# A change to a kernel

A Trainium2 kernel in raw Bass. Each change is traced through the code before it is run; then its result is given, and at the end why.

## The inputs

From the reference program:

~~~python
kernel_name = 'mk_pixart_resid_d1_seqx_r2_b1ee68'
~~~

The reference program's inputs, by name, type and shape:

~~~text
x: float32 [4, 1024, 512]
ctx_1024: float32 [4, 64, 512]
condB_tau: float32 [4]
fside_BxS2_0: float32 [4, 64]
L0_xcond_Wq: float32 [512, 512]
L0_xcond_bq: float32 [512]
L0_xcond_Wk: float32 [512, 512]
L0_xcond_bk: float32 [512]
L0_xcond_Wv: float32 [512, 512]
L0_xcond_bv: float32 [512]
L0_xcond_Wo: float32 [512, 512]
L0_xcond_bo: float32 [512]
L0_ffn_gate_w: float32 [8, 512]
L0_ffn_up_w: float32 [8, 512, 512]
L0_ffn_up_b: float32 [8, 512]
L0_ffn_down_w: float32 [8, 512, 512]
L0_ffn_down_b: float32 [8, 512]
L0_ffn_sh_up_w: float32 [512, 512]
L0_ffn_sh_up_b: float32 [512]
L0_ffn_sh_down_w: float32 [512, 512]
L0_ffn_sh_down_b: float32 [512]
~~~

## The kernel

This version passes the check below. Parts that the changes do not touch are left out, as marked.

~~~python
from contextlib import ExitStack
import numpy as np
import concourse.bass as bass
from concourse import mybir
F32 = mybir.dt.float32
F16 = mybir.dt.float16
BF16 = mybir.dt.bfloat16
I32 = mybir.dt.int32
ALU = mybir.AluOpType
ACT = mybir.ActivationFunctionType
AX = mybir.AxisListType
P = 128
B, S, D, H, SK = 4, 1024, 512, 16, 64
DK = D // H
KB = D // P
TOKENS = B * S
TILES = TOKENS // P
TB = S // P
PAIRS = H // 2
QUADS = H // 4
VW = 2 * DK + 2
E = 8
PLACES = E + 1
# ... lines 24 to 26 left out
WSCALE = 16.0
EPS = 1e-5
# ... lines 29 to 32 left out
HI, LO = 0, 1
PRODUCTS = ((HI, HI), (HI, LO), (LO, HI))
def build_program(nc, x, ctxT, tau, delta, wqT, wkT, wvT, woT, bq, bk, bv, bo,
                  gateT, ffn_w, up_b, down_b, out, stop_after=None):
    ctx = ExitStack()
    with ctx:
        def sb(name, shape, dt=F32):
            return ctx.enter_context(nc.sbuf_tensor(name, shape, dt))
        def sem(name):
            return ctx.enter_context(nc.semaphore(name))
# ... lines 43 to 47 left out
        ARENA = 51620
        arena = sb("arena", [P, ARENA])
        small = sb("small", [P, 1300])
        cuts = {"small": 0}
# ... lines 52 to 56 left out
        def keep(words, dt=F32):
            return cut(small, "small", words, dt)
# ... lines 59 to 61 left out
        upb = keep(PLACES * KB)
# ... lines 63 to 66 left out
        gate = keep(2 * KB * E // 2, F16).rearrange("p (h k e) -> p h k e", h=2, k=KB)
        tau_k = keep(B)
        bq_c = keep(KB)
        bk_c = keep(KB)
        upb_raw = keep(PLACES * KB)
        stat1 = keep(2 * 6).rearrange("p (i c) -> p i c", i=2)
        mv1 = keep(2 * 2).rearrange("p (i c) -> p i c", i=2)
# ... lines 74 to 81 stand in the diff
        rstd2 = keep(1)
        rowmax = keep(2 * H).rearrange("p (i h) -> p i h", i=2)
        rden = keep(H)
        ones3 = keep(P // 2, BF16)[0:3, :]
        cuts["att"] = ATT0
        def att(words, dt=F32):
            return cut(arena, "att", words, dt)
        wq = att(KB * D, F16).rearrange("p (h k n) -> p h k n", h=2, k=KB)
        wo = att(KB * D, F16).rearrange("p (h k n) -> p h k n", h=2, k=KB)
        kblk = att(B * QUADS * 4 * SK).rearrange("p (b g n) -> p b g n", b=B, g=QUADS)
        vblk = att(3 * B * PAIRS * VW // 2, BF16).rearrange("p (s b r n) -> p s b r n", s=3, b=B, r=PAIRS)
        delta3 = att(B * SK // 2, BF16)[0:3, :].rearrange("p (b n) -> p b n", b=B)
        bo_b = att(D)
        xT = att(2 * KB * S // 2, F16).rearrange("p (h k t) -> p h k t", h=2, k=KB)
        qT = att(2 * KB * 4 * P).rearrange("p (i k t) -> p i k t", i=2, k=KB)
# ... lines 97 to 104 stand in the diff
        ohl = att(D, F16).rearrange("p (h n) -> p h n", h=2)
        oT = att(D, F16).rearrange("p (h k t) -> p h k t", h=2, k=KB)
        xrow = att(2 * XROW).rearrange("p (i n) -> p i n", i=2)
        xn2 = att(D)
        nT = att(D, F16).rearrange("p (h k t) -> p h k t", h=2, k=KB)
        wstage = att(2 * D).rearrange("p (i n) -> p i n", i=2)
        assert cuts["att"] <= ARENA, cuts["att"]
        cuts["pro"] = 0
        def pro(words, dt=F32):
            return cut(arena, "pro", words, dt)
        wk_f = pro(KB * D).rearrange("p (k n) -> p k n", k=KB)
        wv_f = pro(KB * D).rearrange("p (k n) -> p k n", k=KB)
        wq_f = pro(KB * D).rearrange("p (k n) -> p k n", k=KB)
        wo_f = pro(KB * D).rearrange("p (k n) -> p k n", k=KB)
        gate_f = pro(KB * E).rearrange("p (k e) -> p k e", k=KB)
        ctx_f = pro(KB * B * SK).rearrange("p (k b n) -> p k b n", k=KB, b=B)
        ctx_2 = pro(KB * B * 2 * SK).rearrange("p (k b d n) -> p k b d n", k=KB, b=B, d=2)
        k_f = pro(KB * B * SK).rearrange("p (k b n) -> p k b n", k=KB, b=B)
        v_f = pro(B * D).rearrange("p (b r n) -> p b r n", b=B, r=PAIRS)
        bv_b = pro(D)
        tau_b = pro(B)
# ... lines 126 to 131 stand in the diff
            return cut(arena, "ffn", words, dt)
        downb = ffn(PLACES * D).rearrange("p (e n) -> p e n", e=PLACES)
        NROW = 3
        RBUF = ROW + TOPK
        NSLOT = 6
        slots0 = cuts["ffn"]
# ... lines 138 to 156 left out
        psum = ctx.enter_context(nc.psum_tensor("psum", [P, 8, 512], F32))
# ... lines 158 to 161 left out
        gate_ps = psum[:, 4, VW:VW + E]
        turn_ps = psum[:, 6, :]
        turn16_ps = turn_ps.bitcast(F16).rearrange("p (h k t) -> p h k t", h=2, k=KB)
        proj_ps = psum[:, 7, :]
        eturn16_ps = [psum[:, 0 + i, :].bitcast(F16).rearrange("p (h k t) -> p h k t", h=2, k=KB) for i in range(2)]
        up_ps = [psum[:, 2 + i, :] for i in range(2)]
        down_ps = [psum[:, 4 + i, :] for i in range(2)]
# ... lines 169 to 181 stand in the diff
        ln1_guess, ln1_steps, ln2_guess, ln2_steps, ln1_log, ln2_log = (
            sem("ln1_guess"), sem("ln1_steps"), sem("ln2_guess"), sem("ln2_steps"), sem("ln1_log"), sem("ln2_log"))
        xhi_done, xlo_done, xturn_done, xT_ready = sem("xhi_done"), sem("xlo_done"), sem("xturn_done"), sem("xT_ready")
        q_mm, q_ready = sem("q_mm"), sem("q_ready")
        scores_done, max_done, sub_done, exp_done, plo_done = (
            sem("scores_done"), sem("max_done"), sem("sub_done"), sem("exp_done"), sem("plo_done"))
        pturn_done, pT_ready, att_done, rden_done, norm_done = (
            sem("pturn_done"), sem("pT_ready"), sem("att_done"), sem("rden_done"), sem("norm_done"))
        ohi_done, olo_done, oturn_done, oT_ready, proj_done = (
            sem("ohi_done"), sem("olo_done"), sem("oturn_done"), sem("oT_ready"), sem("proj_done"))
        xres_loaded = s2("xres_loaded")
        xres_biased, x1_done, ln2_stats, ln2_mv, ln2_rstd, ln2_done = (
            sem("xres_biased"), sem("x1_done"), sem("ln2_stats"), sem("ln2_mv"), sem("ln2_rstd"), sem("ln2_done"))
        nhi_done, nlo_done, nturn_done, nT_ready, gate_done, logits_ready = (
            sem("nhi_done"), sem("nlo_done"), sem("nturn_done"), sem("nT_ready"), sem("gate_done"), sem("logits_ready"))
        xrow_stored = s2("xrow_stored")
        wstage_loaded = s2("wstage_loaded")
        wst_hi, wst_split = sem("wst_hi"), sem("wst_split")
        passed = sem("passed")
        def settled(eng):
            eng.sem_inc(passed, 1)
        def tiled(b, c):
            return b * TB + c
# ... lines 205 to 221 left out
        def split_products(eng, dst, lhs, rhs):
            n = 0
            for k in range(KB):
                for a, c in PRODUCTS:
                    last = eng.matmul(dst, lhs(a, k), rhs(c, k), start=(n == 0), stop=(n == 3 * KB - 1))
                    n += 1
            return last
        def bcast_rows(ap, n):
            return ap.rearrange("(o n) -> o n", o=1).to_broadcast([n, ap.shape[0]])
# ... lines 231 to 255 stand in the diff
                            sp.wait_ge(x1_done, tiled(b, t))
                            sp.dma_start(xres[:, (t + 1) % 2, :],
                                         x[bass.ds(tiled(b, t + 1), 1)].rearrange("o p n -> p (o n)")
                                         ).then_inc(xres_loaded[(t + 1) % 2], 16)
                            sp.wait_ge(wst_split, tiled(b, t))
                            c = (t + 1) % TB
                            sp.dma_start(wstage[:, (t + 1) % 2, :],
# ... lines 263 to 269 stand in the diff
                            sp.dma_start(xrows[bass.ds(tiled(b, t - 1), 1)].rearrange("o p n -> p (o n)"),
                                         xrow[:, (t - 1) % 2, :]).then_inc(xrow_stored[(t - 1) % 2], 16)
                batches(sp, batch)
# ... lines 273 to 276 left out
            def _(act):
                def guess(i, count, mv, root, mv_done, log_done, done):
                    act.wait_ge(mv_done, count)
                    y = root[:, i, 0:1]
                    act.activation(y, mv, ACT.Ln, bias=eps_c).then_inc(log_done, 1)
                    act.wait_ge(log_done, count)
                    act.activation(y, y, ACT.Exp, scale=-0.5).then_inc(done, 1)
                def guess_1(i, count):
                    guess(i, count, mv1[:, i, 1:2], root1, ln1_mv, ln1_log, ln1_guess)
# ... lines 286 to 288 left out
                act.dma_start(tau_b, bcast_rows(tau, P)).then_inc(small_loaded, 16)
                act.dma_start(delta_f[0:3, :], bcast_rows(delta, 3)).then_inc(small_loaded, 16)
                act.dma_start(bq_c, bq).then_inc(small_loaded, 16)
                act.dma_start(bk_c, bk).then_inc(small_loaded, 16)
                act.dma_start(upb_raw, up_b).then_inc(small_loaded, 16)
                act.dma_start(gate_f, gateT.rearrange("(k p) e -> p k e", p=P)).then_inc(small_loaded, 16)
                act.dma_start(bv_b, bcast_rows(bv, P)).then_inc(small_loaded, 16)
# ... lines 296 to 312 stand in the diff
                        act.wait_ge(q_mm, q_count)
                    c = m % TB
                    act.activation(xT[:, :, :, c * P:(c + 1) * P], turn16_ps, ACT.Copy).then_inc(xT_ready, 1)
                def q_out(q, count, s_count=None):
# ... lines 317 to 319 left out
                    act.activation(qT[:, (q // KB) % 2, q % KB, :], proj_ps, ACT.Identity,
                                   bias=bq_c[:, q % KB:q % KB + 1], scale=1.0 / WSCALE).then_inc(q_ready, 1)
                def exps(i, count, pt_count=None):
                    act.wait_ge(sub_done, count)
                    if pt_count is not None:
# ... lines 325 to 344 stand in the diff
                for q in range(KB + 1):
                    q_out(q, q + 1)
                exps(0, 1)
                act.wait_ge(vblk_ready, B)
# ... lines 349 to 357 stand in the diff
                            act.wait_ge(att_done, tiled(b, t))
                            act.activation(pT, probT_ps, ACT.Copy).then_inc(pT_ready, 1)
                        if there(first, last, t - 2):
                            act.wait_ge(nturn_done, tiled(b, t - 1))
                            act.activation(nT, turn16_ps, ACT.Copy).then_inc(nT_ready, 1)
# ... lines 363 to 368 left out
                        if there(first, last, t):
                            act.wait_ge(wstage_loaded[t % 2], b * 64 + 16 * (t // 2 + 1))
                            w = weights[:, bass.ds(b, 1), t // KB, HI, t % KB, :].rearrange("p o n -> p (o n)")
                            act.activation(w, wstage[:, t % 2, :], ACT.Copy, scale=WSCALE).then_inc(wst_hi, 1)
                        q = t + KB + 1
                        if there(first, last, q):
                            q_out(q, tiled(b, q + 1), tiled(b, 4 * (q // KB) - 4))
                        if there(first, last, t - 1):
# ... lines 377 to 384 stand in the diff
                        if there(first, last, t - 2):
# ... lines 386 to 392 stand in the diff
            def _(pool):
                pool.memset(ident, 0.0).then_inc(id0, 1)
                pool.wait_ge(id0, 1)
                pool.affine_select(out=ident, in_=ident, compare_op=ALU.not_equal, fill=1.0, base=0,
                                   pattern=[[-1, P]], channel_multiplier=1).then_inc(id_ready, 1)
                pool.iota(zero_row[:, D:D + 1].bitcast(I32), pattern=[[0, 1]], base=TOKENS,
# ... lines 399 to 424 stand in the diff
                            pool.tensor_tensor(xres[:, t % 2, :], xres[:, t % 2, :], bo_b, ALU.add
                                               ).then_inc(xres_biased, 1)
                        if there(first, last, t + 1):
                            p_lo((t + 1) % 2, tiled(b, t + 2))
                        if there(first, last, t - 1):
# ... lines 430 to 436 stand in the diff
            def _(dve):
                dve.memset(zero_row[:, 0:D], 0.0).then_inc(consts_ready, 1)
                dve.memset(zero_row[:, D + 1:], 0.0).then_inc(consts_ready, 1)
                dve.memset(ones3, 1.0).then_inc(consts_ready, 1)
                dve.memset(eps_c, EPS).then_inc(consts_ready, 1)
# ... lines 442 to 448 stand in the diff
                    y, u = root[:, i, 0:1], root[:, i, 1:2]
                    dve.wait_ge(guess_done, count)
                    dve.scalar_tensor_tensor(out=u, in0=var, scalar=EPS, in1=y, op0=ALU.add, op1=ALU.mult
                                             ).then_inc(steps_done, 1)
                    dve.wait_ge(steps_done, count * 2 - 1)
                    dve.tensor_scalar(u, u, y, -0.5, ALU.mult, ALU.mult).then_inc(steps_done, 1)
# ... lines 455 to 468 stand in the diff
                    dve.tensor_reduce(rowmax[:, i, :], s3, AX.X, ALU.max).then_inc(max_done, 1)
                    dve.wait_ge(max_done, count)
                    if lo_count is not None:
                        dve.wait_ge(plo_done, lo_count)
# ... lines 473 to 495 stand in the diff
                    step(dve.tensor_copy(delta_p[0:3], delta_f[0:3]))
                    step(dve.tensor_tensor(delta_f[0:3], delta_f[0:3], delta_p[0:3], ALU.subtract))
                    if i == 0:
                        step(dve.tensor_scalar(delta_s[0:3], delta_p[0:3], ident[0:3, 0:1], None, ALU.mult))
                    else:
                        step(dve.scalar_tensor_tensor(out=delta_s[0:3], in0=delta_p[0:3],
# ... lines 502 to 518 stand in the diff
                        ins = dve.tensor_tensor(
                            v_f[r, b, :, c], psum[r, 2 + b % 2, :].rearrange("p (r n) -> p r n", r=PAIRS)[:, :, c],
                            bv_b[r].rearrange("p (r n) -> p r n", r=PAIRS)[:, :, c], ALU.add)
                        if j == 1:
                            ins.then_inc(v_read, 1)
                    dve.wait_ge(v_read, b + 1)
                    for i in range(3):
                        ins = dve.tensor_copy(vblk[:, i, b, :, 0:2 * DK], v_f[:, b])
                        if i < 2:
# ... lines 528 to 541 stand in the diff
                        if there(first, last, t - 1):
                            i = (t - 1) % 2
# ... lines 544 to 547 left out
                            dve.scalar_tensor_tensor(out=x1, in0=proj_ps, scalar=1.0 / WSCALE, in1=xres[:, i, :],
                                                     op0=ALU.mult, op1=ALU.add).then_inc(x1_done, 1)
                            dve.wait_ge(x1_done, tiled(b, t))
                            dve.bn_stats(stat2, x1).then_inc(ln2_stats, 1)
                            dve.wait_ge(ln2_stats, tiled(b, t))
                            settled(dve)
                            dve.bn_aggr(mv2, stat2).then_inc(ln2_mv, 1)
                        if there(first, last, t):
                            dve.wait_ge(att_done, tiled(b, t + 1))
                            dve.reciprocal(rden.rearrange("p (r j) -> p r j", r=PAIRS),
                                           att_ps[:, :, 2 * DK:VW]).then_inc(rden_done, 1)
                            dve.wait_ge(rden_done, tiled(b, t + 1))
                            dve.tensor_tensor(att_o.rearrange("p (r j n) -> p r j n", r=PAIRS, j=2),
                                              att_ps[:, :, 0:2 * DK].rearrange("p r (j n) -> p r j n", j=2),
                                              rden.rearrange("p (r j) -> p r j", r=PAIRS).unsqueeze(3)
                                              .to_broadcast([P, PAIRS, 2, DK]), ALU.mult).then_inc(norm_done, 1)
                            dve.wait_ge(norm_done, tiled(b, t + 1))
                            dve.wait_ge(oturn_done, tiled(b, t))
                            dve.tensor_copy(ohl[:, HI, :], att_o).then_inc(ohi_done, 1)
                            dve.wait_ge(ohi_done, tiled(b, t + 1))
                            dve.tensor_tensor(ohl[:, LO, :], att_o, ohl[:, HI, :], ALU.subtract).then_inc(olo_done, 1)
                        if there(first, last, t - 1):
                            newton(rstd2, tiled(b, t), mv2[:, 1:2], root2, 0, ln2_guess, ln2_steps, ln2_rstd)
                            dve.wait_ge(ln2_rstd, tiled(b, t))
# ... lines 572 to 588 stand in the diff
                def scores(b, col, qi):
                    for a in range(2):
                        bank = scores_ps[:, a * 512:(a + 1) * 512]
                        for j in range(2):
                            g = 2 * a + j
                            pe.matmul(bank[:, j * 256:(j + 1) * 256], qT[:, qi, g, col:col + P],
                                      kblk[:, bass.ds(b, 1), g, :].rearrange("p o n -> p (o n)"),
# ... lines 596 to 599 left out
                def x_turn(m, count):
                    pe.wait_ge(xlo_done, count(1))
                    transposes(pe, turn16_ps, xhl[:, m % 2], KB).then_inc(xturn_done, 1)
                def project_q(q):
                    half = (q // KB) % 2
                    split_products(pe, proj_ps,
                                   lambda part, k: wq[:, part, k, (q % KB) * P:(q % KB + 1) * P],
# ... lines 607 to 633 stand in the diff
                        pe.wait_ge(q_ready, q)
                    project_q(q)
                pe.wait_ge(q_ready, KB)
                pe.wait_ge(kblk_ready, QUADS)
                pe.wait_ge(delta_ready, 1)
                pe.wait_ge(k_read, QUADS)
                scores(0, 0, 0)
# ... lines 641 to 646 stand in the diff
                            pe.wait_ge(plo_done, tiled(b, t + 1))
                            pe.wait_ge(pT_ready, tiled(b, t))
# ... lines 649 to 654 left out
                        if there(first, last, t - 1):
                            pe.wait_ge(oT_ready, tiled(b, t))
                            pe.wait_ge(q_ready, tiled(b, min(t + KB + 1, TB) if last else t + KB + 1))
                            split_products(pe, proj_ps, lambda part, k: oT[:, part, k, :],
                                           lambda part, k: wo[:, part, k, :]).then_inc(proj_done, 1)
# ... lines 660 to 690 left out
                        if there(first, last, t - 2):
                            pe.wait_ge(nT_ready, tiled(b, t - 1))
                            split_products(pe, gate_ps, lambda part, k: nT[:, part, k, :],
                                           lambda part, k: gate[:, part, k, :]).then_inc(gate_done, 1)
# ... lines 695 to 702 left out
        consts2, iotas_ready, picked, prefix_done, softmax_sub, softmax_exp, routed = (
            sem("consts2"), sem("iotas_ready"), sem("picked"), sem("prefix_done"), sem("softmax_sub"),
            sem("softmax_exp"), sem("routed"))
        pads_placed, pads_scattered = sem("pads_placed"), sem("pads_scattered")
        route_step, downb_loaded = sem("route_step"), sem("downb_loaded")
# ... lines 708 to 713 left out
        before = rt(1, P, F16).rearrange("p a c -> p (a c)")
# ... lines 715 to 717 left out
        first, second, places_f = rt(), rt(), rt()
# ... lines 719 to 724 left out
        used, count = used_count[:, 0, :], used_count[:, 1, :]
# ... lines 726 to 733 left out
        def stage_sems(tag):
            names = ("turned", "eT_ready", "up_done", "biased", "silu_done", "hhi_done", "hidden_split",
                     "down_done", "bias_ready", "y_done")
            return [sem(f"{tag}_{n}") for n in names]
# ... lines 738 to 757 left out
        def split_hidden(dve, j, silu_done, hhi_done, hidden_split, count):
            dve.wait_ge(silu_done, count)
            dve.tensor_copy(hhl[:, j, HI, :], hid).then_inc(hhi_done, 1)
            dve.wait_ge(hhi_done, count)
            dve.tensor_tensor(hhl[:, j, LO, :], hid, hhl[:, j, HI, :], ALU.subtract).then_inc(hidden_split, 1)
        TI = 6
        row_loaded = [sem(f"row_loaded{i}") for i in range(NROW)]
        x1_loaded = [sem(f"x1_loaded{i}") for i in range(NROW)]
        scattered = [sem(f"scattered{i}") for i in range(NROW)]
        (turned, eT_ready, up_done, biased, silu_done, hhi_done, hidden_split, down_done, x1_biased,
         y_done) = stage_sems("shared")
        meta_copied = sem("meta_copied")
        y_stored = s2("y_stored")
        estage_loaded = s2("estage_loaded")
        est_scaled, est_split = sem("est_scaled"), sem("est_split")
        CHUNKS = [[0, 1], [2], [3], [4, 5], [6], [7], [], []]
        NBODY2 = PLACES - EARLY
        with nc.Block() as block:
# ... lines 776 to 816 left out
            def _(act):
                def turned_out(i, count, up_count=None):
# ... lines 819 to 821 left out
                    act.activation(eT[:, i % 2], eturn16_ps[i % 2], ACT.Copy).then_inc(eT_ready, 1)
                def silu(i, count, split_count=None):
# ... lines 824 to 826 left out
                    act.activation(hid, pre[:, i % 2, :], ACT.Silu, scale=1.0 / WSCALE).then_inc(silu_done, 1)
# ... lines 828 to 830 left out
                act.activation(shifted, shifted, ACT.Exp).then_inc(softmax_exp, 1)
                silu(0, 1)
                def body(b, last):
                    for t in range(TI + 2 * last):
# ... lines 835 to 838 left out
                        for j in CHUNKS[t]:
# ... lines 840 to 842 left out
                            act.activation(estage[:, j % 2, :], estage[:, j % 2, :], ACT.Copy,
                                           scale=WSCALE).then_inc(est_scaled, 1)
                bodies(act, NBODY2, body)
            @block.gpsimd
            def _(pool):
# ... lines 848 to 877 left out
                def body(b, last):
                    tiles = TI + 2 * last
                    for t in range(tiles):
# ... lines 881 to 891 left out
                        for j in CHUNKS[t]:
# ... lines 893 to 895 left out
                            pool.tensor_tensor(w[LO], estage[:, j % 2, :], w[HI], ALU.subtract).then_inc(est_split, 1)
# ... lines 897 to 901 left out
            def _(dve):
                def bias(i, count, silu_count=None):
# ... lines 904 to 911 left out
                def step(instruction):
                    nonlocal steps
                    steps += 1
                    instruction.then_inc(route_step, 1)
                    dve.wait_ge(route_step, steps)
# ... lines 917 to 923 left out
                dve.tensor_tensor(shifted, logits, over_experts(top), ALU.subtract).then_inc(softmax_sub, 1)
# ... lines 925 to 938 left out
                dve.tensor_tensor(picks16, first, second, ALU.add).then_inc(picked, 1)
# ... lines 940 to 950 left out
                src = totals
                for n, shift in enumerate((1, 2, 4, 8, 16)):
                    dst = sums[n % 2]
                    step(dve.tensor_tensor(dst[:, shift:], src[:, shift:], src[:, :-shift], ALU.add))
                    step(dve.tensor_copy(dst[:, :shift], src[:, :shift]))
                    src = dst
# ... lines 957 to 961 left out
                for n, shift in enumerate((1, 2, 4)):
                    dst = ends[n % 2]
# ... lines 964 to 979 left out
                dve.tensor_scalar(slot_place, slot_sum, 1.0, float(E), ALU.add, ALU.min).then_inc(routed, 1)
# ... lines 981 to 985 left out
                dve.tensor_tensor(pad_pos, pad_sum, pad_f, ALU.add).then_inc(pads_placed, 1)
# ... lines 987 to 1003 left out
            def _(pe):
# ... lines 1005 to 1015 left out
                pe.matmul(psum[:, 7, 0:TILES * E], ones_m, flat, start=True, stop=True).then_inc(prefix_done, 1)
# ... lines 1017 to 1031 left out
        slot_loaded = [sem(f"slot_loaded{i}") for i in range(NSLOT)]
# ... lines 1033 to 1040 left out
        with nc.Block() as block:
# ... lines 1042 to 1057 left out
            def _(act):
                def turned_out(i, count, up_count=None):
# ... lines 1060 to 1062 left out
                    act.activation(eT[:, i % 2], eturn16_ps[i % 2], ACT.Copy).then_inc(eT_ready, 1)
                def silu(i, count, split_count=None):
# ... lines 1065 to 1067 left out
                    act.activation(hid, pre[:, i % 2, :], ACT.Silu, scale=1.0 / WSCALE).then_inc(silu_done, 1)
# ... lines 1069 to 1071 left out
                def body(b, last):
                    for t in range(slots_of(last)):
# ... lines 1074 to 1081 left out
                        act.activation(wbias, downb[:, bass.ds(place, 1), :].rearrange("p o n -> p (o n)"), ACT.Copy,
                                       scale=slots[:, t, bass.ds(D + place, 1)]).then_inc(bias_weighted, 1)
                bodies(act, BODIES, body)
            @block.gpsimd
            def _(pool):
                def body(b, last):
                    for t in range(slots_of(last)):
# ... lines 1089 to 1091 left out
                        pool.indirect_dma_start(
# ... lines 1093 to 1095 left out
                            in_=yout[:, t % 2, :], in_offset=None, compute_op=ALU.add).then_inc(added[t % 2], 16)
# ... lines 1097 to 1100 left out
            def _(dve):
                def bias(i, n, count, silu_count=None):
# ... lines 1103 to 1112 left out
                def body(b, last):
                    for t in range(slots_of(last)):
# ... lines 1115 to 1123 left out
                        dve.scalar_tensor_tensor(out=yout[:, t % 2, :], in0=down_ps[t % 2],
                                                 scalar=slots[:, t, bass.ds(D + E + place, 1)],
                                                 in1=wbias, op0=ALU.mult, op1=ALU.add).then_inc(y_done, 1)
# ... lines 1127 to 1186 left out
~~~

## The check

Each version is built for the chip and then run in the instruction-level simulator with its race detector on. The run must end, and the outputs must be finite and agree with the reference within bounds. A version can fail by a data race, a semaphore race, a deadlock, NaN or inf, wrong values, a read of memory that it has not written, or a refusal by the build. The simulator fills memory that was never written with NaN and refuses most reads of bytes that still belong to an earlier tile.

## Change 1, to the kernel above

~~~diff
--- before.py
+++ after.py
@@ -74,8 +74,6 @@
         rstd1 = keep(2)
         root1 = keep(2 * 2).rearrange("p (i c) -> p i c", i=2)
         root2 = keep(2).rearrange("p (i c) -> p i c", i=1)
-        var1 = keep(2)
-        var2 = keep(1)
         eps_c = keep(1)
         stat2 = keep(6)
         mv2 = keep(2)
@@ -97,8 +95,10 @@
         xin = att(2 * D).rearrange("p (i n) -> p i n", i=2)
         xn1 = att(2 * D).rearrange("p (i n) -> p i n", i=2)
         xhl = att(2 * D, F16).rearrange("p (i h n) -> p i h n", i=2, h=2)
+        x_first = arena[:, cuts["att"]:cuts["att"] + TB * D].rearrange("p (t n) -> p t n", t=TB)
         prob = att(2 * H * SK).rearrange("p (i n) -> p i n", i=2)
         phl = att(2 * H * SK, F16).rearrange("p (i h n) -> p i h n", i=2, h=2)
+        assert TB * D <= 4 * H * SK
         pT = att(H * SK, F16).rearrange("p (h r t) -> p h r t", h=2, r=PAIRS)
         xres = att(2 * D).rearrange("p (i n) -> p i n", i=2)
         att_o = att(D)
@@ -126,6 +126,11 @@
         delta_f = pro(B * SK)
         delta_p = pro(B * SK // 2, BF16)
         delta_s = pro(B * SK)
+        HALF = TB // 2
+        FIRST = TB + 1
+        stat0 = pro(FIRST * 6).rearrange("p (t c) -> p t c", t=FIRST)
+        mv0 = pro(FIRST * 2).rearrange("p (t c) -> p t c", t=FIRST)
+        root0 = pro(3 * FIRST).rearrange("p (c t) -> p c t", c=3)
         assert cuts["pro"] <= ATT0
         cuts["ffn"] = FFN0
         def ffn(words, dt=F32):
@@ -169,13 +174,18 @@
         def s2(name):
             return [sem(f"{name}0"), sem(f"{name}1")]
         id0, id_ready, consts_ready = sem("id0"), sem("id_ready"), sem("consts_ready")
+        v_loaded = sem("v_loaded")
         kv_loaded, q_loaded, misc_loaded, small_loaded, o_loaded = (
             sem("kv_loaded"), sem("q_loaded"), sem("misc_loaded"), sem("small_loaded"), sem("o_loaded"))
         ctx2_ready, k_mm, k_read, kblk_ready, v_mm, v_read = (
             sem("ctx2_ready"), sem("k_mm"), sem("k_read"), sem("kblk_ready"), sem("v_mm"), sem("v_read"))
-        vblk_ready, pro_dve, pro_act, w_scaled, w_split, tau_ready, delta_ready, pro_pe = (
-            sem("vblk_ready"), sem("pro_dve"), sem("pro_act"), sem("w_scaled"), sem("w_split"),
-            sem("tau_ready"), sem("delta_ready"), sem("pro_pe"))
+        vblk_ready, pro_dve, w_scaled, w_hi_ready, w_split, tau_ready, delta_ready, cleared = (
+            sem("vblk_ready"), sem("pro_dve"), sem("w_scaled"), sem("w_hi_ready"), sem("w_split"),
+            sem("tau_ready"), sem("delta_ready"), sem("cleared"))
+        first_loaded = s2("first_loaded")
+        first_stats, first_mv, first_log, first_guess, first_steps, first_rstd = (
+            sem("first_stats"), sem("first_mv"), sem("first_log"), sem("first_guess"), sem("first_steps"),
+            sem("first_rstd"))
         trash_zeroed = sem("trash_zeroed")
         xin_loaded = s2("xin_loaded")
         ln1_stats, ln1_mv, ln1_rstd, ln1_done = sem("ln1_stats"), sem("ln1_mv"), sem("ln1_rstd"), sem("ln1_done")
@@ -231,25 +241,26 @@
         with nc.Block() as block:
             @block.sync
             def _(sp):
-                sp.dma_start(xin[:, 0, :], x[0]).then_inc(xin_loaded[0], 16)
-                sp.dma_start(xin[:, 1, :], x[1]).then_inc(xin_loaded[1], 16)
-                sp.dma_start(wq_f, wqT.rearrange("(k p) n -> p k n", p=P)).then_inc(q_loaded, 16)
+                sp.dma_start(x_first[:, 0:HALF, :], x[0:HALF].rearrange("t p n -> p t n")).then_inc(first_loaded[0], 16)
                 sp.dma_start(ctx_f, ctxT.rearrange("(k p) (b n) -> p k b n", p=P, b=B)).then_inc(kv_loaded, 16)
                 sp.dma_start(wk_f, wkT.rearrange("(k p) n -> p k n", p=P)).then_inc(kv_loaded, 16)
-                sp.dma_start(wv_f, wvT.rearrange("(k p) n -> p k n", p=P)).then_inc(kv_loaded, 16)
+                sp.dma_start(x_first[:, HALF:, :], x[HALF:TB].rearrange("t p n -> p t n")).then_inc(first_loaded[1], 16)
+                sp.dma_start(xin[:, 0, :], x[TB]).then_inc(xin_loaded[0], 16)
+                sp.dma_start(wv_f, wvT.rearrange("(k p) n -> p k n", p=P)).then_inc(v_loaded, 16)
+                sp.dma_start(wq_f, wqT.rearrange("(k p) n -> p k n", p=P)).then_inc(q_loaded, 16)
                 sp.dma_start(wo_f, woT.rearrange("(k p) n -> p k n", p=P)).then_inc(o_loaded, 16)
-                for m in range(2, TB):
-                    sp.wait_ge(ln1_done, m - 1)
-                    sp.dma_start(xin[:, m % 2, :], x[m]).then_inc(xin_loaded[m % 2], 16)
+                sp.dma_start(xin[:, 1, :], x[TB + 1]).then_inc(xin_loaded[1], 16)
                 sp.dma_start(xres[:, 0, :], x[0]).then_inc(xres_loaded[0], 16)
                 sp.dma_start(wstage[:, 0, :], ffn_w[0, 0, 0:P, :]).then_inc(wstage_loaded[0], 16)
                 def load_x(b, c):
                     sp.wait_ge(ln1_done, tiled(b, c - 1))
-                    sp.dma_start(xin[:, c % 2, :], x[bass.ds(tiled(b, c), 1)].rearrange("o p n -> p (o n)")
+                    tile = tiled(b, c)
+                    if c == 2 * TB:
+                        tile = (b + 2) % B * TB
+                    sp.dma_start(xin[:, c % 2, :], x[bass.ds(tile, 1)].rearrange("o p n -> p (o n)")
                                  ).then_inc(xin_loaded[c % 2], 16)
                 def batch(b, first, last):
-                    if not last:
-                        load_x(b, TB)
+                    if not first and not last:
                         load_x(b, TB + 1)
                     for t in range(TB + last):
                         if there(first, last, t + 1):
@@ -263,7 +274,7 @@
                                          ffn_w[bass.ds(b + (t + 1) // TB, 1), c // KB,
                                                (c % KB) * P:(c % KB + 1) * P, :].rearrange("o p n -> p (o n)")
                                          ).then_inc(wstage_loaded[(t + 1) % 2], 16)
-                        if not last and t + 2 < TB:
+                        if not last and t + 2 <= TB:
                             load_x(b, TB + t + 2)
                         if there(first, last, t - 1):
                             sp.wait_ge(nlo_done, tiled(b, t))
@@ -296,17 +307,17 @@
                 act.dma_start(bo_b, bcast_rows(bo, P)).then_inc(small_loaded, 16)
                 act.wait_ge(consts_ready, 5)
                 act.dma_start(out[TOKENS:TOKENS + P, :], zero_row[:, 0:D]).then_inc(trash_zeroed, 16)
-                guess_1(0, 1)
-                guess_1(1, 2)
-                act.wait_ge(small_loaded, 128)
-                act.wait_ge(q_loaded, 16)
-                act.activation(wq[:, HI], wq_f, ACT.Copy, scale=WSCALE)
-                act.activation(wq_f, wq_f, ACT.Copy, scale=WSCALE).then_inc(w_scaled, 1)
+                act.wait_ge(first_mv, FIRST)
+                act.wait_ge(consts_ready, 5)
+                act.activation(root0[:, 0, :], mv0[:, :, 1], ACT.Ln, bias=eps_c).then_inc(first_log, 1)
+                act.wait_ge(first_log, 1)
+                act.activation(root0[:, 0, :], root0[:, 0, :], ACT.Exp, scale=-0.5).then_inc(first_guess, 1)
                 def x_hi(m, count):
                     act.wait_ge(ln1_done, count(1))
                     if m >= 2:
                         act.wait_ge(xturn_done, count(-1))
-                    act.activation(xhl[:, m % 2, HI, :], xn1[:, m % 2, :], ACT.Copy).then_inc(xhi_done, 1)
+                    src = x_first[:, m, :] if m < TB else xn1[:, m % 2, :]
+                    act.activation(xhl[:, m % 2, HI, :], src, ACT.Copy).then_inc(xhi_done, 1)
                 def x_turned(m, count, q_count=None):
                     act.wait_ge(xturn_done, count(1))
                     if q_count is not None:
@@ -325,20 +336,24 @@
                         act.wait_ge(pturn_done, pt_count)
                     act.activation(phl[:, i, HI, :], prob[:, i, :], ACT.Exp)
                     act.activation(prob[:, i, :], prob[:, i, :], ACT.Exp).then_inc(exp_done, 1)
-                x_hi(0, lambda c: 0 + c)
-                x_hi(1, lambda c: 1 + c)
-                act.activation(gate[:, HI], gate_f, ACT.Copy, scale=WSCALE)
-                act.activation(gate_f, gate_f, ACT.Copy, scale=WSCALE).then_inc(w_scaled, 1)
-                act.activation(upb, upb_raw, ACT.Copy, scale=WSCALE)
-                for g in range(KB):
+                def k_out(g):
                     act.wait_ge(k_mm, g + 1)
                     act.activation(k_f[:, g], psum[:, g % 2, 0:B * SK].rearrange("p (b n) -> p b n", b=B),
                                    ACT.Identity, bias=bk_c[:, g:g + 1]).then_inc(k_read, 1)
+                x_hi(0, lambda c: 0 + c)
+                x_hi(1, lambda c: 1 + c)
+                act.wait_ge(small_loaded, 128)
+                act.activation(gate[:, HI], gate_f, ACT.Copy, scale=WSCALE).then_inc(w_hi_ready, 1)
+                act.activation(upb, upb_raw, ACT.Copy, scale=WSCALE)
                 for m in range(TB):
+                    if m == KB:
+                        act.wait_ge(q_loaded, 16)
+                        act.activation(wq[:, HI], wq_f, ACT.Copy, scale=WSCALE).then_inc(w_hi_ready, 1)
                     x_turned(m, lambda c, m=m: m + c)
-                    if m + 2 < TB:
-                        guess_1(m % 2, m + 3)
+                    if m + 2 < FIRST:
                         x_hi(m + 2, lambda c, m=m: m + 2 + c)
+                    if m < KB:
+                        k_out(m)
                 act.wait_ge(o_loaded, 16)
                 act.activation(wo[:, HI], wo_f, ACT.Copy, scale=WSCALE)
                 act.activation(wo_f, wo_f, ACT.Copy, scale=WSCALE).then_inc(w_scaled, 1)
@@ -349,9 +364,6 @@
                 act.wait_ge(kblk_ready, KB)
                 act.wait_ge(w_split, 3)
                 def batch(b, first, last):
-                    if not last:
-                        guess_1(0, tiled(b, TB + 1))
-                        x_hi(TB, lambda c: tiled(b, TB + c))
                     for t in range(TB + 2 * last):
                         if there(first, last, t):
                             act.wait_ge(pturn_done, tiled(b, t + 1))
@@ -377,8 +389,8 @@
                             act.wait_ge(ln2_done, tiled(b, t))
                             act.activation(xrow[:, (t - 1) % 2, D:].bitcast(F16)[:, 0:D], xn2, ACT.Copy
                                            ).then_inc(nhi_done, 1)
-                        if not last and t + 1 < TB:
-                            guess_1((t + 1) % 2, tiled(b, TB + t + 2))
+                        if not last:
+                            guess_1((t + 1) % 2, tiled(b, t + 1))
                         if there(first, last, t):
                             act.wait_ge(oturn_done, tiled(b, t + 1))
                             act.activation(oT, turn16_ps, ACT.Copy).then_inc(oT_ready, 1)
@@ -386,7 +398,7 @@
                             act.wait_ge(gate_done, tiled(b, t - 1))
                             act.activation(logits[:, bass.ds(tiled(b, t - 2), 1), :].rearrange("p o e -> p (o e)"),
                                            gate_ps, ACT.Copy, scale=1.0 / WSCALE).then_inc(logits_ready, 1)
-                        if not last and t + 1 < TB:
+                        if not last:
                             x_hi(TB + t + 1, lambda c, t=t: tiled(b, TB + t + 1 + c))
                 batches(act, batch)
             @block.gpsimd
@@ -399,26 +411,22 @@
                           channel_multiplier=1).then_inc(consts_ready, 1)
                 def x_lo(m, count):
                     pool.wait_ge(xhi_done, count(1))
-                    pool.tensor_tensor(xhl[:, m % 2, LO, :], xn1[:, m % 2, :], xhl[:, m % 2, HI, :],
+                    src = x_first[:, m, :] if m < TB else xn1[:, m % 2, :]
+                    pool.tensor_tensor(xhl[:, m % 2, LO, :], src, xhl[:, m % 2, HI, :],
                                        ALU.subtract).then_inc(xlo_done, 1)
                 def p_lo(i, count):
                     pool.wait_ge(exp_done, count)
                     pool.tensor_tensor(phl[:, i, LO, :], prob[:, i, :], phl[:, i, HI, :],
                                        ALU.subtract).then_inc(plo_done, 1)
-                def w_lo(dst, src, hi, n):
-                    pool.wait_ge(w_scaled, n)
-                    pool.tensor_tensor(dst, src, hi, ALU.subtract).then_inc(w_split, 1)
-                w_lo(wq[:, LO], wq_f, wq[:, HI], 1)
-                x_lo(0, lambda c: 0 + c)
-                x_lo(1, lambda c: 1 + c)
-                w_lo(gate[:, LO], gate_f, gate[:, HI], 2)
-                for m in range(2, TB):
+                pool.memset(v_f, 0.0).then_inc(cleared, 1)
+                pool.memset(kblk, 0.0).then_inc(cleared, 1)
+                pool.wait_ge(cleared, 2)
+                for m in range(FIRST):
                     x_lo(m, lambda c, m=m: m + c)
-                w_lo(wo[:, LO], wo_f, wo[:, HI], 3)
+                pool.wait_ge(w_scaled, 1)
+                pool.tensor_tensor(wo[:, LO], wo_f, wo[:, HI], ALU.subtract).then_inc(w_split, 1)
                 p_lo(0, 1)
                 def batch(b, first, last):
-                    if not last:
-                        x_lo(TB, lambda c: tiled(b, TB + c))
                     for t in range(TB + last):
                         if there(first, last, t):
                             pool.wait_ge(xres_loaded[t % 2], b * 64 + 16 * (t // 2 + 1))
@@ -430,7 +438,7 @@
                             pool.wait_ge(nhi_done, tiled(b, t))
                             hl = xrow[:, (t - 1) % 2, D:].bitcast(F16)
                             pool.tensor_tensor(hl[:, D:], xn2, hl[:, 0:D], ALU.subtract).then_inc(nlo_done, 1)
-                        if not last and t + 1 < TB:
+                        if not last:
                             x_lo(TB + t + 1, lambda c, t=t: tiled(b, TB + t + 1 + c))
                 batches(pool, batch)
             @block.vector
@@ -442,7 +450,7 @@
                 def stats1(m, count, loaded):
                     dve.wait_ge(xin_loaded[m % 2], loaded)
                     dve.bn_stats(stat1[:, m % 2, :], xin[:, m % 2, :]).then_inc(ln1_stats, 1)
-                    dve.wait_ge(ln1_stats, count(1))
+                    dve.wait_ge(ln1_stats, count)
                     settled(dve)
                     dve.bn_aggr(mv1[:, m % 2, :], stat1[:, m % 2, :]).then_inc(ln1_mv, 1)
                 def newton(dst, count, var, root, i, guess_done, steps_done, done):
@@ -455,14 +463,13 @@
                     dve.wait_ge(steps_done, count * 2)
                     dve.scalar_tensor_tensor(out=dst, in0=u, scalar=1.5, in1=y, op0=ALU.add, op1=ALU.mult
                                              ).then_inc(done, 1)
-                def norm1(m, count):
+                def norm1(m, count, tile):
                     i = m % 2
-                    newton(rstd1[:, i:i + 1], count(1), mv1[:, i, 1:2], root1, i, ln1_guess, ln1_steps, ln1_rstd)
-                    dve.wait_ge(ln1_rstd, count(1))
-                    if m >= 2:
-                        dve.wait_ge(xlo_done, count(-1))
-                    dve.tensor_scalar(xn1[:, m % 2, :], xin[:, m % 2, :], mv1[:, m % 2, 0:1],
-                                      rstd1[:, m % 2:m % 2 + 1], ALU.subtract, ALU.mult).then_inc(ln1_done, 1)
+                    newton(rstd1[:, i:i + 1], count, mv1[:, i, 1:2], root1, i, ln1_guess, ln1_steps, ln1_rstd)
+                    dve.wait_ge(ln1_rstd, count)
+                    dve.wait_ge(xlo_done, tile - 1)
+                    dve.tensor_scalar(xn1[:, i, :], xin[:, i, :], mv1[:, i, 0:1],
+                                      rstd1[:, i:i + 1], ALU.subtract, ALU.mult).then_inc(ln1_done, 1)
                 def max_sub(i, count, lo_count=None):
                     s3 = scores_ps.rearrange("p (h k) -> p h k", h=H)
                     dve.wait_ge(scores_done, count)
@@ -473,23 +480,43 @@
                     dve.tensor_tensor(prob[:, i, :].rearrange("p (h k) -> p h k", h=H), s3,
                                       rowmax[:, i, :].unsqueeze(2).to_broadcast([P, H, SK]),
                                       ALU.subtract).then_inc(sub_done, 1)
-                for m in range(2):
-                    stats1(m, lambda c, m=m: m + c, 16)
-                for m in range(2):
-                    norm1(m, lambda c, m=m: m + c)
+                def first_tile(m):
+                    return x_first[:, m, :] if m < TB else xin[:, 0, :]
+                for m in range(FIRST):
+                    if m % HALF == 0 and m < TB:
+                        dve.wait_ge(first_loaded[m // HALF], 16)
+                    elif m == TB:
+                        dve.wait_ge(xin_loaded[0], 16)
+                    dve.bn_stats(stat0[:, m, :], first_tile(m)).then_inc(first_stats, 1)
+                for m in range(FIRST):
+                    dve.wait_ge(first_stats, m + 1)
+                    dve.bn_aggr(mv0[:, m, :], stat0[:, m, :]).then_inc(first_mv, 1)
+                dve.wait_ge(first_guess, 1)
+                guess, term, root = root0[:, 0, :], root0[:, 1, :], root0[:, 2, :]
+                dve.scalar_tensor_tensor(out=term, in0=mv0[:, :, 1], scalar=EPS, in1=guess, op0=ALU.add, op1=ALU.mult
+                                         ).then_inc(first_steps, 1)
+                dve.wait_ge(first_steps, 1)
+                dve.tensor_tensor(term, term, guess, ALU.mult).then_inc(first_steps, 1)
+                dve.wait_ge(first_steps, 2)
+                dve.tensor_scalar(term, term, -0.5, 1.5, ALU.mult, ALU.add).then_inc(first_steps, 1)
+                dve.wait_ge(first_steps, 3)
+                dve.tensor_tensor(root, term, guess, ALU.mult).then_inc(first_rstd, 1)
+                dve.wait_ge(first_rstd, 1)
+                for m in range(FIRST):
+                    dst = x_first[:, m, :] if m < TB else xn1[:, 0, :]
+                    dve.tensor_scalar(dst, first_tile(m), mv0[:, m, 0:1], root[:, m:m + 1], ALU.subtract, ALU.mult
+                                      ).then_inc(ln1_done, 1)
                 steps = 0
                 def step(instruction):
                     nonlocal steps
                     steps += 1
                     instruction.then_inc(pro_dve, 1)
                     dve.wait_ge(pro_dve, steps)
-                step(dve.memset(kblk, 0.0))
-                step(dve.memset(v_f, 0.0))
                 step(dve.memset(vblk[:, :, :, :, 2 * DK:], 0.0))
                 step(dve.memset(vblk[0:SK, 0, :, :, 2 * DK], 1.0))
                 step(dve.memset(vblk[SK:P, 0, :, :, 2 * DK + 1], 1.0))
                 dve.wait_ge(small_loaded, 128)
-                step(dve.tensor_scalar(tau_k, tau_b, float(DK) ** -0.5, None, ALU.mult))
+                dve.tensor_scalar(tau_k, tau_b, float(DK) ** -0.5, None, ALU.mult).then_inc(tau_ready, 1)
                 dve.wait_ge(id_ready, 1)
                 step(dve.tensor_scalar(delta_f[0:3], delta_f[0:3], float(DK) ** -0.5, None, ALU.mult))
                 for i in range(3):
@@ -502,17 +529,26 @@
                                                       scalar=ident[0:3, i:i + 1], in1=delta_s[0:3],
                                                       op0=ALU.mult, op1=ALU.add))
                 dve.tensor_copy(delta3.rearrange("p b n -> p (b n)"), delta_s[0:3]).then_inc(delta_ready, 1)
-                dve.wait_ge(kv_loaded, 48)
+                dve.wait_ge(kv_loaded, 32)
                 for d in range(2):
                     dve.tensor_copy(ctx_2[:, :, :, d, :], ctx_f).then_inc(ctx2_ready, 1)
+                def w_lo(dst, src, hi, n):
+                    dve.wait_ge(w_hi_ready, n)
+                    dve.scalar_tensor_tensor(out=dst, in0=src, scalar=WSCALE, in1=hi, op0=ALU.mult, op1=ALU.subtract
+                                             ).then_inc(w_split, 1)
+                w_lo(gate[:, LO], gate_f, gate[:, HI], 1)
+                dve.wait_ge(cleared, 2)
+                dve.wait_ge(tau_ready, 1)
                 for g in range(QUADS):
                     dve.wait_ge(k_read, g + 1)
                     for j in range(4):
                         r = slice(j * DK, (j + 1) * DK)
-                        last = dve.tensor_tensor(kblk[r, :, g, j * SK:(j + 1) * SK], k_f[r, g],
-                                                 tau_k[r, :].unsqueeze(2).to_broadcast([DK, B, SK]), ALU.mult)
-                    last.then_inc(kblk_ready, 1)
+                        ins = dve.tensor_tensor(kblk[r, :, g, j * SK:(j + 1) * SK], k_f[r, g],
+                                                tau_k[r, :].unsqueeze(2).to_broadcast([DK, B, SK]), ALU.mult)
+                    ins.then_inc(kblk_ready, 1)
                 for b in range(B):
+                    if b == 2:
+                        w_lo(wq[:, LO], wq_f, wq[:, HI], 2)
                     dve.wait_ge(v_mm, b + 1)
                     for j in range(2):
                         r, c = slice(j * SK, (j + 1) * SK), slice(j * DK, (j + 1) * DK)
@@ -528,14 +564,9 @@
                             step(ins)
                             step(dve.tensor_tensor(v_f[:, b], v_f[:, b], vblk[:, i, b, :, 0:2 * DK], ALU.subtract))
                     ins.then_inc(vblk_ready, 1)
-                for m in range(2, TB):
-                    stats1(m, lambda c, m=m: m + c, 16 * (m // 2 + 1))
-                    norm1(m, lambda c, m=m: m + c)
+                dve.wait_ge(xlo_done, TB)
                 max_sub(0, 1)
                 def batch(b, first, last):
-                    if not last:
-                        stats1(TB, lambda c: tiled(b, TB + c), b * 64 + 64 + 16)
-                        norm1(TB, lambda c: tiled(b, TB + c))
                     for t in range(TB + last):
                         if there(first, last, t + 1):
                             max_sub((t + 1) % 2, tiled(b, t + 2), tiled(b, t))
@@ -572,17 +603,17 @@
                             if not (first and t == 1):
                                 dve.wait_ge(nlo_done, tiled(b, t - 1))
                             dve.tensor_scalar(xn2, x1, mv2[:, 0:1], rstd2, ALU.subtract, ALU.mult).then_inc(ln2_done, 1)
-                        if not last and t + 1 < TB:
-                            stats1(TB + t + 1, lambda c, t=t: tiled(b, TB + t + 1 + c),
-                                   b * 64 + 16 * ((TB + t + 1) // 2 + 1))
+                        if not last:
+                            m = TB + t + 1
+                            stats1(m, tiled(b, t + 1), b * 64 + 16 * ((m - TB) // 2 + 1))
                         if there(first, last, t):
                             dve.wait_ge(wst_hi, tiled(b, t + 1))
                             w = [weights[:, bass.ds(b, 1), t // KB, h, t % KB, :].rearrange("p o n -> p (o n)")
                                  for h in range(2)]
                             dve.scalar_tensor_tensor(out=w[LO], in0=wstage[:, t % 2, :], scalar=WSCALE, in1=w[HI],
                                                      op0=ALU.mult, op1=ALU.subtract).then_inc(wst_split, 1)
-                        if not last and t + 1 < TB:
-                            norm1(TB + t + 1, lambda c, t=t: tiled(b, TB + t + 1 + c))
+                        if not last:
+                            norm1(TB + t + 1, tiled(b, t + 1), tiled(b, TB + t + 1))
                 batches(dve, batch)
             @block.tensor
             def _(pe):
@@ -607,27 +638,34 @@
                                    lambda part, k: xT[:, part, k, half * 512:(half + 1) * 512]).then_inc(q_mm, 1)
                 pe.wait_ge(id_ready, 1)
                 pe.wait_ge(consts_ready, 5)
-                pe.wait_ge(kv_loaded, 48)
-                for g in range(QUADS):
+                def keys(g):
+                    if g == 0:
+                        pe.wait_ge(kv_loaded, 32)
                     if g >= 2:
                         pe.wait_ge(k_read, g - 1)
                     for k in range(KB):
-                        last = pe.matmul(psum[:, g % 2, 0:B * SK], wk_f[:, k, g * P:(g + 1) * P],
-                                         ctx_f[:, k].rearrange("p b n -> p (b n)"), start=(k == 0), stop=(k == KB - 1))
-                    last.then_inc(k_mm, 1)
-                pe.wait_ge(ctx2_ready, 2)
-                for b in range(B):
+                        ins = pe.matmul(psum[:, g % 2, 0:B * SK], wk_f[:, k, g * P:(g + 1) * P],
+                                        ctx_f[:, k].rearrange("p b n -> p (b n)"), start=(k == 0), stop=(k == KB - 1))
+                    ins.then_inc(k_mm, 1)
+                def values(b):
+                    if b == 0:
+                        pe.wait_ge(v_loaded, 16)
+                        pe.wait_ge(ctx2_ready, 2)
                     if b >= 2:
                         pe.wait_ge(v_read, b - 1)
                     for k in range(KB):
-                        last = pe.matmul(psum[:, 2 + b % 2, :], ctx_2[:, k, b].rearrange("p d n -> p (d n)"),
-                                         wv_f[:, k, :], start=(k == 0), stop=(k == KB - 1))
-                    last.then_inc(v_mm, 1)
+                        ins = pe.matmul(psum[:, 2 + b % 2, :], ctx_2[:, k, b].rearrange("p d n -> p (d n)"),
+                                        wv_f[:, k, :], start=(k == 0), stop=(k == KB - 1))
+                    ins.then_inc(v_mm, 1)
                 for m in range(TB):
                     if m >= 1:
                         pe.wait_ge(xT_ready, m)
                     x_turn(m, lambda c, m=m: m + c)
-                pe.wait_ge(w_split, 3)
+                    if m < KB:
+                        keys(m)
+                    else:
+                        values(m - KB)
+                pe.wait_ge(w_split, 2)
                 for q in range(KB + 1):
                     pe.wait_ge(xT_ready, 4 if q < KB else TB)
                     if q >= 1:
@@ -641,6 +679,7 @@
                 pe.wait_ge(vblk_ready, B)
                 pe.wait_ge(sub_done, 1)
                 scores(0, P, 0)
+                pe.wait_ge(w_split, 3)
                 def batch(b, first, last):
                     for t in range(TB + 2 * last):
                         if there(first, last, t):
~~~

### Trace

1. Hunks in order.
   - var1 and var2 leave small.
   - x_first is laid over prob and phl.
   - The pro cut gains stat0, mv0 and root0.
   - Semaphores are added: v_loaded, w_hi_ready, cleared, first_*. pro_act and pro_pe go.
   - SP loads x_first in two halves, then xin for tiles 8 and 9. load_x runs one tile further.
   - ACT does one batched guess, writes gate and wq HI without the scaled copies, interleaves k_out with x_turned, and shifts guess_1 and x_hi by one tile.
   - Pool clears v_f and kblk, runs x_lo for nine tiles, and keeps only the wo LO split.
   - DVE does nine-tile statistics and normalisation, the gate and wq LO splits, and shifts stats1 and norm1.
   - PE interleaves keys and values with x_turn, and waits `w_split` 2 and later 3.

2. Space. x_first needs 8*512 = 4096 words. prob is 2048 words and phl is 2048 words, so the view ends exactly at phl's end. The pro cut grows by 54+18+27 = 99 words, to 15623 by the printed sizes. ATT0 is in left-out lines. The printed att sizes without xrow sum to about 32990 of 51620, and with a 1024-word XROW the att part is about 35040, so an ATT0 up to about 16580 would fit. The total cannot be formed; nothing printed shows an overflow.

3. Does prob overwrite x_first too early? DVE has `dve.wait_ge(xlo_done, TB)` before `max_sub(0, 1)`. x_lo(7) waits for x_hi(7), so value 8 covers both readers of all eight tiles. phl is written by exps after sub_done, which follows. Closed by that wait.

4. First statistics. bn_stats(0) waits first_loaded[0], m=4 waits first_loaded[1], and m=8 waits xin_loaded[0] at 16. bn_aggr(m) waits first_stats m+1, so at m=8 all nine reads of x_first are complete before the in-place tensor_scalar. ACT waits first_mv 9, then Ln, first_log, Exp, first_guess. DVE forms (var+eps)*y, times y, times -0.5 plus 1.5, times y, with a wait between each pair; `dve.wait_ge(first_rstd, 1)` stands before root is used as a pointer scalar. The Trainium skill's VectorE page warns that a same-engine read-after-write needs such a semaphore, and it is there. eps_c is covered by consts_ready 5.

5. Steady x counts.
   - Batch 0, t=0: tile 9 in slot 1, loaded 16, ln1 count 1. SP gave xin[1] its first 16.
   - t=1: tile 10, slot 0, wants 32. load_x(0,10) waits ln1_done 9, which is tile 8 done, and gives 32.
   - t=7: tile 16, slot 0, wants 80. Loads of 10, 12, 14, 16 bring 16 to 80.
   - Batch 1, t=0: tile 17, slot 1, wants 80, given by load_x(1,9), which waits ln1_done 16.
   - Batch 2, t=7 wants 208 = 16+3*64. The tile index is (2+2)%4*8 = 0, in bounds and unused.

   The x index stays inside the 32 tiles.

6. Buffers behind it. norm1 of tile 9 waits xlo_done 8, and of tile 10 waits 9, which is tile 8's reader. x_hi(9) waits ln1_done 10 and xturn_done 8. Tile 16 sits in xhl slot 0, and the next batch would turn it from slot 0 too (that PE line is left out).

7. Deadlock in the prologue? PE x_turn(0) needs xlo 1, which needs xhi 1, which needs ln1_done 1: all free. keys(2) needs k_read 1, given by k_out(0), which follows x_turned(0). values(0) at m=4 needs v_loaded and ctx2_ready 2; DVE reaches that after small_loaded, id_ready and kv_loaded 32. values(2) needs v_read 1, and values(3) needs v_read 2. DVE at b=2 waits w_hi_ready 2, which ACT raises at m=4 before x_turned(4). No cycle.

8. v_f and kblk are now cleared by Pool. `pool.memset(kblk, 0.0).then_inc(cleared, 1)` and the v_f one are both awaited through `dve.wait_ge(cleared, 2)` before DVE touches either. All increments of cleared come from Pool and the wait takes the whole sum. tau_k has tau_ready. kv_loaded 32 is the sum of its two DMAs, and v_loaded has its own.

9. w_split: who increments it? Formerly Pool alone did, in order wq, gate, wo. Now DVE does gate LO and wq LO, and Pool does `pool.tensor_tensor(wo[:, LO], ...).then_inc(w_split, 1)`. PE waits `pe.wait_ge(w_split, 2)` before project_q, which reads wq[:, LO]. Can gate plus wo make 2?

10. Order of wo LO. Pool needs x_lo(8) and w_scaled 1. w_scaled comes from ACT after its m loop and o_loaded. The last loop wait is xturn_done 8. PE issues x_turn(7) after values(2), which waits v_read 1, so DVE needs only to have finished the v reads of b=0. wq LO stands at `if b == 2:`, after all of b=1 on DVE. Nothing in Pool's chain waits for b=1's end or for wq LO.

11. Does something later on PE save it? values(3) waits v_read 2, raised in b=1 before the three vblk copies, their subtractions and wq LO. So PE can stand at the wait with w_split = 1 (gate) while DVE still works on vblk for b=1. If ACT's two wo passes and Pool's subtraction finish first, w_split is 2 with wq LO unwritten. project_q would then read unfinished wq[:, LO]. The 2 is reachable by {gate, wq} or by {gate, wo}.

12. Is it likely in time? wo needs two 2048-element ACT passes and one Pool subtraction after x_turn(7), so wq LO probably lands first in the simulated schedule. That keeps the numbers right but does not order the increments. The Pool increment is also unordered with the PE wait for 2. The later `pe.wait_ge(w_split, 3)` takes the full sum and is sound, as is ACT's wait for 3. consts_ready also mixes engines, but it is only awaited at its total of 5 in the printed lines.

13. Other shared counters. w_hi_ready is raised by ACT only; ln1_done and xlo_done each have one engine. k_read, k_mm, v_mm and v_read have one source each. PSUM banks 0/1 for keys, 2/3 for values and 6 for turns are held apart by k_read, v_read and xT_ready.

14. Weighing. The layout, the counts and the arithmetic hold as far as printed. The one fault is w_split: a partial-sum wait on a semaphore that two unordered engines raise. It exists on every schedule as a missing order, while actual stale reading of wq LO is only possible. The forecast is that the race detector reports a semaphore race at PE's wait for 2; a data race on wq LO is the second way it could appear.

Verdict before the run: it fails with a semaphore race (chance of passing: 7 in 100).

### Result

The version failed with a semaphore race.

~~~text
SemaphoreRace: Pool (I-1399) increments semaphore 119:w_split from 2 to 3 and is not ordered after PE (I-3143)'s wait for it >= 2, which can be met by DVE (I-1767) (incremented it to 2) and also by this update: on hardware the wait may pass after either.
~~~

## Trying a fix

Steps 9 to 11 found this fault: semaphore 119, `w_split`, goes from 2 to 3 by Pool I-1399, unordered after PE I-3143's wait for 2, which counts DVE I-1767. Pool's increment can be put after both DVE increments; a Pool wait for 2 supplies that for every waiter.

~~~diff
--- before.py
+++ after.py
@@ -425,4 +425,5 @@
                     x_lo(m, lambda c, m=m: m + c)
                 pool.wait_ge(w_scaled, 1)
+                pool.wait_ge(w_split, 2)
                 pool.tensor_tensor(wo[:, LO], wo_f, wo[:, HI], ALU.subtract).then_inc(w_split, 1)
                 p_lo(0, 1)
~~~

Both DVE increments now precede Pool's, so only gate and wq can meet PE's wait for 2; the totals stay at 3. The new risk is a deadlock, but DVE reaches wq LO using only Pool's clears and its `x_lo` calls, all issued before the new wait. ACT's wait for 3 also comes after everything DVE needs there. A second fault hidden behind this one, most likely in the left-out lines, is the main remaining risk. Chance of passing: 86 in 100.

The patched version passed the check.

The patched version passed, so no hidden fault showed; it was not run on a chip. The patch cures the fault. It gives up the overlap of Pool's wo subtraction with DVE's work up to wq LO; `p_lo(0, 1)` already stood behind that work, through `exp_done` and `sub_done`. The forecast names "only Pool's clears and its `x_lo` calls"; DVE also needs Pool's `id_ready`, by `dve.wait_ge(id_ready, 1)`, which comes earlier still, so no deadlock follows. No other printed place needs mending.

## Why change 1 failed

For a wait for at least a count, an increment that it did not count is safe when ordered after the wait, or after the increments counted; the message states the case where it is neither. Before the change Pool made all three increments and PE waited for the full 3.

The result on a chip could be wrong: the Trainium skill's architecture page says the engines run in parallel and synchronise only through semaphores, so `project_q` could read an unfinished `wq[:, LO]`.

The trace in hindsight. The forecast was right. Steps 9 to 11 decided it, and they hold: they split the three increments into DVE's two and Pool's one, and showed that gate plus wo also reach 2.

Recounted: slot 0 of `xin` reaches 16 + 4*16 = 80 in batch 0 and 208 in batch 2, and the pro cut totals 15623 words.

The message bears on step 12: in this run DVE's increment reached 2 first, with Pool's after it. The pass of the patched version backs steps 3 to 8 in the simulator. The possible data race on `wq[:, LO]` has the same cause, and the patched version does not have it.

Step 4 has a slip: eight of the nine `bn_stats` read `x_first`, and the ninth reads `xin[:, 0, :]`; its conclusion stands.

Step 2 rested on the unseen ATT0 and XROW, and step 6 partly on a left-out PE line.

To carry over. Where a wait asks for less than the full sum of a semaphore, name the increments that it counts, and check that every other increment is ordered after the wait or after the counted ones. Check this again when a change moves increments to another engine or lowers a wait.
